# Cross-attention residual add moved from the Vector engine into the PSUM accumulation, with the x2 evacuation and LN3 statistics reworked

A Trainium2 kernel in raw Bass, reviewed for correctness before it was run.

## The reference

~~~python
import numpy as np
import jax
import jax.numpy as jnp
def _softmax(x, axis=-1):
    return jax.nn.softmax(x, axis=axis)
def _gelu(x):
    return jax.nn.gelu(x, approximate=True)
def _silu(x):
    return jax.nn.silu(x)
def _sigmoid(x):
    return jax.nn.sigmoid(x)
def _layernorm(x, axis=-1, eps=1e-05):
    m = jnp.mean(x, axis=axis, keepdims=True)
    v = jnp.var(x, axis=axis, keepdims=True)
    return (x - m) / jnp.sqrt(v + eps)
def _scatter_add(tgt, idx, src, axis=0):
    return tgt.at[idx].add(src)
def _segment_sum(src, seg, n):
    return jax.ops.segment_sum(src, seg, n)
kernel_name = 'mk_decoder_preln_d1_seqx_r8_658dee'
def setup_inputs(seed: int=0):
    np.random.seed(seed)
    _w = jnp.asarray
    def _rec_inputs():
        import jax
        import jax.numpy as jnp
        _rk = jax.random.key(seed)
        x = -0.000125 + 0.9999 * jax.random.normal(jax.random.fold_in(_rk, 1), (2, 512, 128), jnp.float32)
        _lenS = 512 - jax.random.randint(jax.random.fold_in(_rk, 7), (2,), 0, max(1, 512 // 4) + 1, jnp.int32)
        _lenS2 = 32 - jax.random.randint(jax.random.fold_in(_rk, 8), (2,), 0, max(1, 32 // 4) + 1, jnp.int32)
        _ctx_768P = jax.random.normal(jax.random.fold_in(_rk, 11), (2, 16, 96), jnp.float32)
        _ctx_768c = jax.random.dirichlet(jax.random.fold_in(_rk, 511), 0.3 * jnp.ones((16,), jnp.float32), (2, 32))
        _ctx_768t = jnp.einsum('bsk,bkd->bsd', _ctx_768c, _ctx_768P)
        _ctx_768t = _ctx_768t * jax.lax.rsqrt(jnp.mean(jnp.square(_ctx_768t)) + 1e-12) * 0.953939
        ctx_768 = 0.00272024 + 0.999456 * (_ctx_768t + 0.3 * jax.random.normal(jax.random.fold_in(_rk, 611), (2, 32, 96), jnp.float32))
        return (x, ctx_768)
    x, ctx_768 = _rec_inputs()
    def _L0_attn_setup():
        import jax, jax.numpy as jnp
        import numpy as np
        N_HEAD = 16
        NEG_BIG = 10000000000.0
        key = jax.random.key(seed)
        k1, k2, k3 = jax.random.split(key, 3)
        B, T, D = (2, 256, 128)
        x = jax.random.normal(k1, (B, T, D), dtype=jnp.float32)
        W_attn = jax.random.normal(k2, (D, 3 * D), dtype=jnp.float32) * 0.02
        b_attn = jnp.zeros((3 * D,), dtype=jnp.float32)
        W_proj = jax.random.normal(k3, (D, D), dtype=jnp.float32) * 0.02
        b_proj = jnp.zeros((D,), dtype=jnp.float32)
        return {'x': x, 'W_attn': W_attn, 'b_attn': b_attn, 'W_proj': W_proj, 'b_proj': b_proj}
    _L0_attn_all = _L0_attn_setup()
    _L0_attn_in = {k: v for k, v in _L0_attn_all.items() if k in ('W_attn', 'b_attn', 'W_proj', 'b_proj')}
    del _L0_attn_all
    def _L0_xattn_setup():
        import jax, jax.numpy as jnp
        import numpy as np
        B, N, M = (8, 512, 77)
        Q_DIM, CTX_DIM = (128, 96)
        H, D = (16, 64)
        INNER = H * D
        key = jax.random.key(seed)
        ks = jax.random.split(key, 7)
        x = jax.random.normal(ks[0], (B, N, Q_DIM), dtype=jnp.float32)
        context = jax.random.normal(ks[1], (B, M, CTX_DIM), dtype=jnp.float32)
        Wq = jax.random.normal(ks[2], (Q_DIM, INNER), dtype=jnp.float32) * Q_DIM ** (-0.5)
        Wk = jax.random.normal(ks[3], (CTX_DIM, INNER), dtype=jnp.float32) * CTX_DIM ** (-0.5)
        Wv = jax.random.normal(ks[4], (CTX_DIM, INNER), dtype=jnp.float32) * CTX_DIM ** (-0.5)
        Wo = jax.random.normal(ks[5], (INNER, Q_DIM), dtype=jnp.float32) * INNER ** (-0.5)
        bo = jax.random.normal(ks[6], (Q_DIM,), dtype=jnp.float32) * 0.01
        return {'x': x, 'context': context, 'Wq': Wq, 'Wk': Wk, 'Wv': Wv, 'Wo': Wo, 'bo': bo}
    _L0_xattn_all = _L0_xattn_setup()
    _L0_xattn_in = {k: v for k, v in _L0_xattn_all.items() if k in ('Wq', 'Wk', 'Wv', 'Wo', 'bo')}
    del _L0_xattn_all
    def _L0_ffn_setup():
        import jax, jax.numpy as jnp
        import numpy as np
        S, B, H, I, E = (64, 2, 128, 352, 8)
        key = jax.random.key(seed)
        ks = jax.random.split(key, 5)
        return {'hidden_states': jax.random.normal(ks[0], (S, B, H), dtype=jnp.float32), 'router_w': jax.random.normal(ks[1], (E, H), dtype=jnp.float32) * 0.02, 'gate_w': jax.random.normal(ks[2], (E, I, H), dtype=jnp.float32) * 0.02, 'up_w': jax.random.normal(ks[3], (E, I, H), dtype=jnp.float32) * 0.02, 'down_w': jax.random.normal(ks[4], (E, H, I), dtype=jnp.float32) * 0.02}
    _L0_ffn_all = _L0_ffn_setup()
    _L0_ffn_in = {k: v for k, v in _L0_ffn_all.items() if k in ('router_w', 'gate_w', 'up_w', 'down_w')}
    del _L0_ffn_all
    return {'x': x, 'ctx_768': ctx_768, 'L0_attn_W_attn': _L0_attn_in['W_attn'], 'L0_attn_b_attn': _L0_attn_in['b_attn'], 'L0_attn_W_proj': _L0_attn_in['W_proj'], 'L0_attn_b_proj': _L0_attn_in['b_proj'], 'L0_xattn_Wq': _L0_xattn_in['Wq'], 'L0_xattn_Wk': _L0_xattn_in['Wk'], 'L0_xattn_Wv': _L0_xattn_in['Wv'], 'L0_xattn_Wo': _L0_xattn_in['Wo'], 'L0_xattn_bo': _L0_xattn_in['bo'], 'L0_ffn_router_w': _L0_ffn_in['router_w'], 'L0_ffn_gate_w': _L0_ffn_in['gate_w'], 'L0_ffn_up_w': _L0_ffn_in['up_w'], 'L0_ffn_down_w': _L0_ffn_in['down_w']}
def reference(x, ctx_768, L0_attn_W_attn, L0_attn_b_attn, L0_attn_W_proj, L0_attn_b_proj, L0_xattn_Wq, L0_xattn_Wk, L0_xattn_Wv, L0_xattn_Wo, L0_xattn_bo, L0_ffn_router_w, L0_ffn_gate_w, L0_ffn_up_w, L0_ffn_down_w):
    import jax
    import jax.numpy as jnp
    def _L0_attn_ref(x, W_attn, b_attn, W_proj, b_proj):
        import jax, jax.numpy as jnp
        import numpy as np
        N_HEAD = 16
        NEG_BIG = 10000000000.0
        B, T, D = x.shape
        H = N_HEAD
        dh = D // H
        qkv = x @ W_attn + b_attn
        q, k, v = jnp.split(qkv, 3, axis=-1)
        q = q.reshape(B, T, H, dh).transpose(0, 2, 1, 3)
        k = k.reshape(B, T, H, dh).transpose(0, 2, 1, 3)
        v = v.reshape(B, T, H, dh).transpose(0, 2, 1, 3)
        w = jnp.einsum('bhqd,bhkd->bhqk', q, k)
        w = w / jnp.sqrt(jnp.float32(dh))
        bias = jnp.tril(jnp.ones((T, T), dtype=w.dtype))
        w = w * bias - NEG_BIG * (1.0 - bias)
        w = jax.nn.softmax(w, axis=-1)
        a = jnp.einsum('bhqk,bhkd->bhqd', w, v)
        a = a.transpose(0, 2, 1, 3).reshape(B, T, D)
        return a @ W_proj + b_proj
    def _L0_xattn_ref(x, context, Wq, Wk, Wv, Wo, bo):
        import jax, jax.numpy as jnp
        import numpy as np
        B, N, M = (8, 512, 77)
        Q_DIM, CTX_DIM = (128, 96)
        H, D = (16, 64)
        INNER = H * D
        scale = D ** (-0.5)
        def heads(t):
            b, s, _ = t.shape
            return t.reshape(b, s, H, D).transpose(0, 2, 1, 3)
        q = heads(x @ Wq)
        k = heads(context @ Wk)
        v = heads(context @ Wv)
        scores = jnp.einsum('bhid,bhjd->bhij', q, k) * scale
        attn = jax.nn.softmax(scores, axis=-1)
        out = jnp.einsum('bhij,bhjd->bhid', attn, v)
        out = out.transpose(0, 2, 1, 3).reshape(x.shape[0], x.shape[1], INNER)
        return out @ Wo + bo
    def _L0_ffn_ref(hidden_states, router_w, gate_w, up_w, down_w):
        import jax, jax.numpy as jnp
        import numpy as np
        S, B, H, I, E = (64, 2, 128, 352, 8)
        router_logits = jnp.einsum('sbh,eh->sbe', hidden_states, router_w)
        routing_indices = jnp.argmax(router_logits, axis=-1)
        out = jnp.zeros_like(hidden_states)
        for e in range(E):
            mask = (routing_indices == e)[..., None]
            xe = jnp.where(mask, hidden_states, 0.0)
            g = jnp.einsum('sbh,ih->sbi', xe, gate_w[e])
            u = jnp.einsum('sbh,ih->sbi', xe, up_w[e])
            ye = jnp.einsum('sbi,hi->sbh', jax.nn.silu(g) * u, down_w[e])
            out = out + jnp.where(mask, ye, 0.0)
        return out
    x = x + _L0_attn_ref(_layernorm(x, axis=-1), L0_attn_W_attn, L0_attn_b_attn, L0_attn_W_proj, L0_attn_b_proj)
    x = x + _L0_xattn_ref(_layernorm(x, axis=-1), ctx_768, L0_xattn_Wq, L0_xattn_Wk, L0_xattn_Wv, L0_xattn_Wo, L0_xattn_bo)
    x = x + _L0_ffn_ref(_layernorm(x, axis=-1), L0_ffn_router_w, L0_ffn_gate_w, L0_ffn_up_w, L0_ffn_down_w)
    return x
_drawn_inputs = setup_inputs
def setup_inputs(seed=0):
    import zlib
    import numpy as np
    out = dict(_drawn_inputs(seed))
    spreads = {'L0_attn_b_attn': (0.0, 0.425), 'L0_attn_b_proj': (0.0, 0.1)}
    factors = {'L0_attn_W_attn': 8.0,
     'L0_attn_W_proj': 3.21,
     'L0_xattn_bo': 6.196,
     'L0_ffn_router_w': 7.184,
     'L0_ffn_gate_w': 6.902,
     'L0_ffn_up_w': 6.842,
     'L0_ffn_down_w': 6.835}
    for name, (base, spread) in spreads.items():
        noise = np.random.default_rng([zlib.crc32(name.encode()), seed]).standard_normal(out[name].shape)
        drawn = base * np.exp(spread * noise) if base else spread * noise
        out[name] = jnp.asarray(drawn.astype(out[name].dtype))
    for name, factor in factors.items():
        out[name] = (out[name] * factor).astype(out[name].dtype)
    return out
~~~

## The kernel before

This version passed the check below.

Parts that the change does not touch are left out, as marked.

~~~python
from contextlib import ExitStack
import concourse.bass as bass
from concourse import mybir
F32 = mybir.dt.float32
BF16 = mybir.dt.bfloat16
I32 = mybir.dt.int32
ALU = mybir.AluOpType
ACT = mybir.ActivationFunctionType
AX = mybir.AxisListType
P = 128
B, T, D = 2, 512, 128
QT = T // P
NT = B * QT
H, DH = 16, 8
GH = 4
NG = B * H // GH
GPB = H // GH
SC = 9 * DH
MP = 2
SA = SC + MP
VW = 32
CT, CW = 32, 96
XH, XD = 16, 64
XC = XH * XD // P
XS = XH * CT
E, I = 8, 352
IC = 3
IR = I - 2 * P
PW = 2 * D + 1
RR = 32
STRIPS = P // RR
NU = (NT * P + E * (RR - 1)) // RR
NS = -(-NU // STRIPS)
READS = ((0, 1), (1, 3), (3, 6), (6, NS))
FILLS = 5
WARM_AGAIN = 3
WARM_LATER = 20
WARM = 12
YB = 4
EPS = 1e-5
LN3_LAG = 4
TA = 5
ROUND = float(1 << 23)
UNITS = 12
KU = 2 * QT
CONST_W = 3 * P + NS * STRIPS + E + NT
# ... lines 47 to 52 left out
def decoder_layer(nc, x, ctx_t, w_attn, b_attn_qk, b_attn_v, w_proj, b_proj, wq_t, wk, wv, wo, bo,
# ... lines 54 to 56 left out
    with ExitStack() as ctx:
        def sb(name, shape, dt=F32):
            return ctx.enter_context(nc.sbuf_tensor(name, shape, dt))
        def sem(name):
            return ctx.enter_context(nc.semaphore(name))
        q_parts_dram = nc.dram_tensor("q_parts_dram", (B, 3, DH, H, T), BF16, kind="Internal").ap()
        k_parts_dram = nc.dram_tensor("k_parts_dram", (B, 5, DH, H, T), BF16, kind="Internal").ap()
        routed_dram = nc.dram_tensor("routed_dram", (NS * P, PW), F32, kind="Internal").ap()
# ... lines 65 to 129 left out
        a_sb = sb("a_sb", [P, B, XS])
        bm_sb = sb("bm_sb", [P, B, 4, D])
        attn_t = xn[:, 0:QT, :].rearrange("p t d -> p (t d)")
        xn2 = xn[:, QT:NT, :]
        xn2_t = xn_t
        xn3_t = sb("xn3_t", [P, P])
        x1 = sb("x1", [P, NT, D])
        xm = sb("xm", [P, 2, XH])
        xe = sb("xe", [P, 2, XS])
        xp = sb("xp", [P, 2, XS])
        xs_sum = sb("xs_sum", [P, 2, XH])
        xp_t = sb("xp_t", [P, 2, XS])
        row = sb("row", [P, NT, PW])
        xn3, x2 = row[:, :, 0:D], row[:, :, D:2 * D]
        row_token = row[:, :, 2 * D].bitcast(I32)
        logit_max = sb("logit_max", [P, NT])
# ... lines 146 to 167 left out
        warm_act = sb("warm_act", [P, 1])
        ps = ctx.enter_context(nc.psum_tensor("ps", [P, 8, T], F32))
        names = """x0_in x1_in warm_ready ln1_sums w_attn_in bias_in const_in ctx_in wkv_in wqo_in proj_in xbias_in
            router_in experts_in const_ready ones_ready dve_chain pool_chain ln1_stats rstd1
            xn_ready xn_tr xn_t_ready qk_mm v_mm v_ready full_ready hi_ready rest_ready mid_ready
            low_ready parts_out0 parts_out1 stack0_first stack0_in stack1_first stack1_in ones_in
            kt_mm kt_read vt_mm vt_read kv_blk_zero a_mm a_read bm_mm bm_read unit_ready unit_read
            mparts_ready m_tr m_t_ready m_rows_even m_rows_odd st_ready exp_done masked pv_done
            o_copied o_tr attn_ready attn_tr attn_t_ready x1_mm x1_ready ln2_stats xn2_ready xn2_tr
            xn2_t_ready xs_mm ln2_sums ln3_sums xmax_ready xsum_ready xsub_ready xexp_done
            xinv_ready xp_ready xp_tr xp_t_ready x2_mm x2_ready ln3_stats xn3_ready xn3_tr
            xn3_t_ready logits_mm chosen_ready counts_mm slot_ready experts_known zero_ready
            zero_out scattered routed_in0 routed_in1 routed_in2 routed_in3 routed_tr routed_t_ready
            gate_mm up_mm silu_done hidden_ready hidden_tr hidden_t_ready y_mm y_ready out_done0
            out_done1 out_done2 out_done3 units_counted beyond_found old_slots beyond_chosen
            shift_known units_placed unit_batch_known bm_ready rstd2 rstd3 vg_ready xb_ready
            gate_up_copied down_copied last_down_copied""".split()
        s = {n: sem(n) for n in names}
        block = ctx.enter_context(nc.Block())
        def bank(n):
            return ps[:, n, :]
        def logits(lo, hi):
            return bank(5 if lo < TA else 1)[:, lo * E:hi * E]
        S_BANK = (0, 1)
        ST_BANK = (2, 4)
        O_BANK = 6
        MISC = 7
        PREP_BANK = (0, 6)
        def tile_offsets(engine, which, n, most):
            registers = [engine.alloc_register(f"offset{which}_{n}_{j}") for j in range(STRIPS)]
            engine.load(registers, unit_expert[0:1, which, STRIPS * n:STRIPS * (n + 1)])
            return [engine.snap(reg, donate=True, min_val=0, max_val=most) for reg in registers]
        @block.sync
        def _(sp):
            sp.dma_start(x_sb[:, 0:QT, :], x[0].rearrange("(t p) d -> p t d", p=P)).then_inc(s["x0_in"], 16)
            sp.dma_start(cst[:], consts).then_inc(s["const_in"], 16)
            sp.dma_start(w_attn_sb[:], w_attn).then_inc(s["w_attn_in"], 16)
            sp.dma_start(x_sb[:, QT:NT, :], x[1].rearrange("(t p) d -> p t d", p=P)).then_inc(s["x1_in"], 16)
            sp.dma_start(ctx_sb[:], ctx_t).then_inc(s["ctx_in"], 16)
            sp.dma_start(wk_sb, wk).then_inc(s["wkv_in"], 16)
            sp.dma_start(wv_sb, wv).then_inc(s["wkv_in"], 16)
            sp.dma_start(wq_sb, wq_t.rearrange("(c p) d -> p c d", p=P)).then_inc(s["wqo_in"], 16)
            sp.dma_start(wo_sb, wo.rearrange("(c p) d -> p c d", p=P)).then_inc(s["wqo_in"], 16)
            def max_rows(i):
                sp.wait_ge(s["m_t_ready"], i + 1)
                for c in range(MP):
                    sp.dma_start(qs[SC + c:SC + c + 1, GH * i:GH * (i + 1), :],
                                 m_t[GH * c:GH * (c + 1), :]).then_inc(s["m_rows_odd" if i % 2 else "m_rows_even"], 16)
            for b in range(B):
                out_sem = s[f"parts_out{b}"]
                for p, ready in enumerate(("hi_ready", "mid_ready", "low_ready")):
                    for w, dst in ((0, q_parts_dram), (1, k_parts_dram)):
                        sp.wait_ge(s[ready], 2 * b + w + 1)
                        if w == 1 and p < 2:
                            sp.dma_start(dst[b, p:p + 4:3].rearrange("c d h t -> (d h) c t"),
                                         part[:, w, p, b, :].unsqueeze(1).to_broadcast([P, 2, T])).then_inc(out_sem, 16)
                        else:
                            sp.dma_start(dst[b, p], part[:, w, p, b, :]).then_inc(out_sem, 16)
                sp.wait_ge(out_sem, 16 * 6)
# ... lines 227 to 254 left out
        def _(act):
            def copy(dst, src):
                return nc.scalar.activation(dst, src, ACT.Copy)
            act.dma_start(b_qk_sb[:], b_attn_qk).then_inc(s["bias_in"], 16)
            act.dma_start(b_v_sb[:], b_attn_v.partition_broadcast(P)).then_inc(s["bias_in"], 16)
            act.wait_ge(s["warm_ready"], 1)
            nc.scalar.activation(warm_act[:], warm[:, 0:1], ACT.Exp)
            def transposed(b):
                act.wait_ge(s["xn_tr"], b + 1)
                copy(xn_t[:, b, :], bank(b)).then_inc(s["xn_t_ready"], 1)
            def qk_parts(b):
                act.wait_ge(s["bias_in"], 32)
# ... lines 267 to 273 left out
                for w in range(2):
                    act.wait_ge(s["rest_ready"], 2 * b + w + 1)
                    copy(part[:, w, 1, b, :], rest[:, w, b, :]).then_inc(s["mid_ready"], 1)
            def context(w, product, read, blk):
                act.wait_ge(s["kv_blk_zero"], 2)
                act.wait_ge(s[product], 1)
                for half in range(2):
                    rows = slice(64 * half, 64 * half + 64)
                    copy(blk[rows, :, :, half, :], ps[rows, 4 + w, :].rearrange("p (c b j) -> p c b j", c=XC, b=B))\
                        .then_inc(s[read], 1)
            transposed(0)
# ... lines 285 to 296 left out
            for n in range(2):
                act.wait_ge(s["a_mm"], n + 1)
                copy(a_sb[:, :, n * 256:(n + 1) * 256].rearrange("p b (c j) -> p b c j", c=4),
                     ps[:, 2 + n, :].rearrange("p (c b j) -> p b c j", c=4, b=B)).then_inc(s["a_read"], 1)
            def o_copy(i):
                act.wait_ge(s["pv_done"], QT * (i + 1))
                if i >= 1:
                    act.wait_ge(s["o_tr"], i)
                copy(o_sb[:, :], bank(O_BANK)).then_inc(s["o_copied"], 1)
            def m_copy(i):
                act.wait_ge(s["m_tr"], i + 1)
                if i >= 1:
                    act.wait_ge(s["m_rows_even" if i % 2 else "m_rows_odd"], 16 * MP * ((i - 1) // 2 + 1))
                copy(m_t[:, :], bank(MISC)[0:MP * GH, 0:T // 2].bitcast(BF16)).then_inc(s["m_t_ready"], 1)
            def exps(i, kt):
                for pair in range(2):
                    u = KU * i + 2 * kt + pair
                    act.wait_ge(s["st_ready"], u + 1)
                    if i >= 1:
                        act.wait_ge(s["pv_done"], QT * (i - 1) + kt + 1)
                    bk = ST_BANK[pair]
                    nc.scalar.activation(probs[:, kt, 2 * pair:2 * pair + 2, kt * P:T],
                                         ps[:, bk:bk + 2, kt * P:T], ACT.Exp,
                                         scale=float(DH) ** -0.5).then_inc(s["exp_done"], 1)
            m_copy(0)
            act.wait_ge(s["bm_mm"], 1)
            copy(bm_sb[:].rearrange("p b c d -> p (b c d)"),
                 ps[:, 4:6, :].rearrange("p a n -> p (a n)")).then_inc(s["bm_read"], 1)
            for i in range(NG):
                exps(i, 0)
                if i >= 1:
                    o_copy(i - 1)
                if i + 1 < NG:
                    m_copy(i + 1)
                for kt in range(1, QT):
                    exps(i, kt)
            o_copy(NG - 1)
            def norm3(t):
                act.wait_ge(s["rstd3"], t + 1)
                nc.scalar.activation(xn3[:, t, :], x2[:, t, :], ACT.Identity, scale=rstd3[:, t:t + 1],
                                     bias=shift3[:, t:t + 1]).then_inc(s["xn3_ready"], 1)
            def st_d(t):
                act.wait_ge(s["xsub_ready"], t + 1)
                nc.scalar.activation(xe[:, t % 2, :], xe[:, t % 2, :], ACT.Exp,
                                     scale=float(XD) ** -0.5).then_inc(s["xexp_done"], 1)
            def st_e(t):
                act.wait_ge(s["xp_tr"], t + 1)
                if t >= 2:
                    act.wait_ge(s["x2_mm"], t - 1)
                copy(xp_t[:, t % 2, :], bank(4)).then_inc(s["xp_t_ready"], 1)
            def st_f(t):
                act.wait_ge(s["xn3_tr"], t + 1)
                if t >= 1:
                    act.wait_ge(s["logits_mm"], t)
                copy(xn3_t[:], bank(2)[:, 0:P]).then_inc(s["xn3_t_ready"], 1)
            for step in range(2, NT + 5):
                late = step >= NT + 2
                for fn, lag in ((st_d, 2), (st_e, 3), (norm3, 5), (st_f, 5)) if late else \
                        ((st_d, 2), (norm3, 5), (st_e, 3), (st_f, 5)):
                    if 0 <= step - lag < NT:
                        fn(step - lag)
                if step == 2:
                    act.wait_ge(s["attn_tr"], 2)
                    act.wait_ge(s["x1_mm"], 1)
                    copy(attn_t[:], bank(PREP_BANK[1])).then_inc(s["attn_t_ready"], 1)
                if step == QT:
                    act.wait_ge(s["xn2_tr"], 2)
                    copy(xn2_t[:, 1, :], bank(PREP_BANK[1])).then_inc(s["xn2_t_ready"], 1)
            def mx_a(n):
                act.wait_ge(s["routed_tr"], n + 1)
                if n >= 2:
                    act.wait_ge(s["up_mm"], n - 1)
                copy(routed_t[:, n % 2, :], bank(0)[:, 0:P]).then_inc(s["routed_t_ready"], 1)
            def mx_b(n):
                act.wait_ge(s["gate_mm"], n + 1)
                if n >= 2:
                    act.wait_ge(s["hidden_ready"], n - 1)
                nc.scalar.activation(act_gate[:, n % 2, :], bank(1 + n % 2)[:, 0:I], ACT.Silu)\
                    .then_inc(s["silu_done"], 1)
            def mx_c(n):
                act.wait_ge(s["hidden_tr"], n + 1)
                if n >= 2:
                    act.wait_ge(s["y_mm"], n - 1)
                copy(hidden_t[:, n % 2, 0:2, :], bank(5)[:, 0:2 * P].rearrange("p (c q) -> p c q", c=2))
                copy(hidden_t[0:IR, n % 2, 2, :], bank(5)[0:IR, 2 * P:3 * P]).then_inc(s["hidden_t_ready"], 1)
            def copy_down(n):
                if n >= 2:
                    act.wait_ge(s["y_mm"], n - 1)
                offs = tile_offsets(act, 1, n, (E - 1) * IC * D)
                for j, off in list(enumerate(offs))[1:STRIPS - 1]:
                    copy(down_unit[:, n % 2, j - 1, :], down_sb[:, bass.ds(off, IC * D)])\
                        .then_inc(s["down_copied"], 1)
            nc.scalar.activation(warm_act[:], warm[:, 0:1], ACT.Silu)
# ... lines 390 to 393 left out
            for step in range(NS + 4):
                for fn, lag in ((mx_a, 0), (mx_b, 1), (mx_c, 2)):
                    if 0 <= step - lag < NS:
                        fn(step - lag)
                if 2 <= step - 2 < NS:
                    copy_down(step - 2)
        @block.gpsimd
        def _(pool):
# ... lines 402 to 412 left out
            def inv_std(ln, b):
                pool.wait_ge(s[f"ln{ln + 1}_stats"], QT * (b + 1))
                tiles = slice(b * QT, (b + 1) * QT)
                link(nc.gpsimd.tensor_scalar(var_eps[:, ln, tiles], mv[:, ln, tiles, 1], EPS, None, ALU.add))
                nc.gpsimd.tensor_tensor(rstd[:, ln, tiles], var_eps[:, ln, tiles], neg_half[:, tiles], ALU.pow)\
                    .then_inc(s[f"rstd{ln + 1}"], 1)
# ... lines 419 to 426 left out
            pool.wait_ge(s["xbias_in"], 32)
            nc.gpsimd.tensor_tensor(xb[:], x_sb[:], b_proj_sb[:, :].unsqueeze(1).to_broadcast([P, NT, D]), ALU.add)\
                .then_inc(s["xb_ready"], 1)
            pool.wait_ge(s["bm_read"], 1)
            first_head = bm_sb[0:CT, :, 0, :]
            nc.gpsimd.tensor_tensor(first_head, first_head, bo_sb[0:CT, :].unsqueeze(1).to_broadcast([CT, B, D]),
                                    ALU.add).then_inc(s["bm_ready"], 1)
            pool.wait_ge(s["v_ready"], B)
            for i in range(NG):
# ... lines 436 to 449 left out
            def inv_std3(t):
                pool.wait_ge(s["ln3_stats"], t + 1)
                link(nc.gpsimd.tensor_scalar(var3[:, t:t + 1], mv[:, 2, t, 1:2], EPS, None, ALU.add))
                nc.gpsimd.tensor_scalar(neg_mean[:, t:t + 1], mv[:, 2, t, 0:1], -1.0, None, ALU.mult)
# ... lines 454 to 472 left out
            for t in range(NT):
                pool.wait_ge(s["xn3_ready"], t + 1)
                pool.wait_ge(s["x2_ready"], t + 1)
                pool.wait_ge(s["slot_ready"], 1 if t < TA else 2)
                nc.gpsimd.indirect_dma_start(routed_dram, bass.IndirectOffsetOnAxis(ap=slot[:, t:t + 1], axis=0),
                                             row[:, t, :], None).then_inc(s["scattered"], 16)
# ... lines 479 to 488 left out
        def _(dve):
# ... lines 490 to 495 left out
            for b in range(B):
                dve.wait_ge(s[f"x{b}_in"], 16)
                for t in range(b * QT, (b + 1) * QT):
                    v.bn_stats(stat[:, 0, t, :], x_sb[:, t, :]).then_inc(s["ln1_sums"], 1)
                for t in range(b * QT, (b + 1) * QT):
                    dve.wait_ge(s["ln1_sums"], t + 1)
                    v.bn_aggr(mv[:, 0, t, :], stat[:, 0, t, :]).then_inc(s["ln1_stats"], 1)
                if b == 0:
                    v.memset(ones_bf[:], 1.0)
# ... lines 505 to 563 left out
            def x1_add(b):
                dve.wait_ge(s["x1_mm"], b + 1)
                dve.wait_ge(s["xb_ready"], 1)
                tiles = slice(b * QT, (b + 1) * QT)
                v.tensor_tensor(x1[:, tiles, :], bank(PREP_BANK[b] + 1).rearrange("p (t d) -> p t d", t=QT),
                                xb[:, tiles, :], ALU.add).then_inc(s["x1_ready"], 1)
            def ln2_sums(b):
                dve.wait_ge(s["x1_ready"], b + 1)
                for t in range(b * QT, (b + 1) * QT):
                    v.bn_stats(stat[:, 1, t, :], x1[:, t, :]).then_inc(s["ln2_sums"], 1)
            def ln2_stats(b):
                for t in range(b * QT, (b + 1) * QT):
                    dve.wait_ge(s["ln2_sums"], t + 1)
                    v.bn_aggr(mv[:, 1, t, :], stat[:, 1, t, :]).then_inc(s["ln2_stats"], 1)
            def norm2(b):
                dve.wait_ge(s["rstd2"], b + 1)
# ... lines 580 to 582 left out
                for t in range(b * QT, (b + 1) * QT):
                    v.tensor_scalar(xn2[:, t % QT, :], x1[:, t, :], mv[:, 1, t, 0:1], rstd[:, 1, t:t + 1],
                                    ALU.subtract, ALU.mult).then_inc(s["xn2_ready"], 1)
            for i in range(NG):
# ... lines 587 to 596 left out
                if i + 2 < NG:
                    maxima(i + 2, 6, UNITS)
                    max_parts(i + 2)
                if i == NG - 2:
                    x1_add(0)
                    ln2_sums(0)
                    ln2_stats(0)
                    norm2(0)
            def heads(ap):
                return ap.rearrange("p (h j) -> p h j", h=XH)
            def over_keys(ap):
                return ap.unsqueeze(2).to_broadcast([P, XH, CT])
            def xmax(t):
                dve.wait_ge(s["xs_mm"], t + 1)
                v.tensor_reduce(xm[:, t % 2, :], heads(bank(t % 2)), AX.X, ALU.max).then_inc(s["xmax_ready"], 1)
            def xsub(t):
                dve.wait_ge(s["xmax_ready"], t + 1)
                if t >= 2:
                    dve.wait_ge(s["xp_ready"], t - 1)
                v.tensor_tensor(heads(xe[:, t % 2, :]), heads(bank(t % 2)), over_keys(xm[:, t % 2, :]),
                                ALU.subtract).then_inc(s["xsub_ready"], 1)
            def xsum(t):
                dve.wait_ge(s["xexp_done"], t + 1)
                v.tensor_reduce(xs_sum[:, t % 2, :], heads(xe[:, t % 2, :]), AX.X, ALU.add).then_inc(s["xsum_ready"], 1)
            def xinv(t):
                dve.wait_ge(s["xsum_ready"], t + 1)
                v.reciprocal(xs_sum[:, t % 2, :], xs_sum[:, t % 2, :]).then_inc(s["xinv_ready"], 1)
            def x2_add(t):
                dve.wait_ge(s["x2_mm"], t + 1)
                v.tensor_tensor(x2[:, t, :], bank(3)[:, 0:P], x1[:, t, :], ALU.add).then_inc(s["x2_ready"], 1)
            def ln3_sums(t):
                dve.wait_ge(s["x2_ready"], t + 1)
                v.bn_stats(stat[:, 2, t, :], x2[:, t, :]).then_inc(s["ln3_sums"], 1)
            def ln3_stats(t):
                dve.wait_ge(s["ln3_sums"], t + 1)
                v.bn_aggr(mv[:, 2, t, :], stat[:, 2, t, :]).then_inc(s["ln3_stats"], 1)
            xmax(0)
            xsub(0)
            attn_out(NG - 1)
            def step_work(step):
                for fn, lag in ((xsub, 2), (xmax, 1), (xsum, 2), (x2_add, 4), (xinv, 2), (ln3_sums, 4), (ln3_stats, 4)):
                    if 0 <= step - lag < NT and (step, fn) != (2, xsub):
                        fn(step - lag)
                    if (step, fn) == (3, xmax):
                        x1_add(1)
                        ln2_sums(1)
                        ln2_stats(1)
                    if (step, fn) == (4, xmax):
                        norm2(1)
            def choose(batch, lo, hi):
                dve.wait_ge(s["logits_mm"], hi)
                n = hi - lo
                lg = logits(lo, hi).rearrange("p (t e) -> p t e", t=n)
                link(v.tensor_reduce(logit_max[:, lo:hi], lg, AX.X, ALU.max))
                if n <= 2:
                    for t in range(lo, hi):
                        ranked = v.scalar_tensor_tensor(out=first[:, t], in0=lg[:, t - lo], scalar=logit_max[:, t:t + 1],
                                                        in1=first_rank, op0=ALU.is_equal, op1=ALU.mult)
                    link(ranked)
                else:
                    link(v.tensor_tensor(first[:, lo:hi], lg, logit_max[:, lo:hi].unsqueeze(2).to_broadcast([P, n, E]),
                                         ALU.is_equal))
                    link(v.tensor_tensor(first[:, lo:hi], first[:, lo:hi],
                                         first_rank.unsqueeze(1).to_broadcast([P, n, E]), ALU.mult))
                link(v.tensor_reduce(first_max[:, lo:hi], first[:, lo:hi], AX.X, ALU.max))
                v.tensor_tensor(chosen_bf[:, lo:hi], first[:, lo:hi],
                                first_max[:, lo:hi].unsqueeze(2).to_broadcast([P, n, E]), ALU.is_equal)\
                    .then_inc(s["chosen_ready"], 1)
            def counted(batch, n):
                c = bank(6 + batch)
                return c[:, 0:E], c[:, E:E + n * E].rearrange("p (t e) -> p t e", t=n)
            def over_t(ap, n):
                return ap.unsqueeze(1).to_broadcast([P, n, E])
            def slots_first():
                dve.wait_ge(s["counts_mm"], 1)
                dve.wait_ge(s["chosen_ready"], 1)
                count, rank = counted(0, TA)
                link(v.tensor_scalar(units_so_far[:, 0], count, (RR - 1) / (2.0 * RR), ROUND, ALU.add, ALU.add))
                link(v.tensor_scalar(units_new[:, 0], units_so_far[:, 0], ROUND, None, ALU.subtract))
                link(v.tensor_tensor_scan(units_end[:, 1:1 + E], units_new[:, 0], zeros_e[:], 0.0, ALU.add, ALU.add))
                start = units_end[:, 0:E]
                link(v.scalar_tensor_tensor(out=slot_e[:, 0:TA], in0=over_t(start, TA), scalar=float(RR), in1=rank,
                                            op0=ALU.mult, op1=ALU.add))
                link(v.tensor_tensor(slot_e[:, 0:TA], slot_e[:, 0:TA], chosen_bf[:, 0:TA], ALU.mult))
                link(v.tensor_reduce(slot_f[:, 0:TA], slot_e[:, 0:TA], AX.X, ALU.add))
                v.tensor_copy(slot[:, 0:TA], slot_f[:, 0:TA]).then_inc(s["slot_ready"], 1)
                link(v.tensor_tensor(old_end[:], start, units_new[:, 0], ALU.add))
            def slots_second():
                n = NT - TA
# ... lines 686 to 689 left out
                tiles = slice(TA, NT)
                v.tensor_scalar(units_so_far[:, 1], count, (RR - 1) / (2.0 * RR), ROUND, ALU.add, ALU.add)\
                    .then_inc(s["units_counted"], 1)
                v.scalar_tensor_tensor(out=beyond[:], in0=over_t(units_new[:, 0], n), scalar=float(RR), in1=rank,
# ... lines 694 to 696 left out
                v.tensor_tensor_scan(units_end[:, 1 + E:1 + 2 * E], units_new[:, 1], zeros_e[:], units_end[:, E:E + 1],
                                     ALU.add, ALU.add).then_inc(s["units_placed"], 1)
                v.scalar_tensor_tensor(out=slot_e[:, tiles], in0=over_t(old_start, n), scalar=float(RR), in1=rank,
                                       op0=ALU.mult, op1=ALU.add).then_inc(s["old_slots"], 1)
                dve.wait_ge(s["beyond_found"], 1)
                v.tensor_tensor(beyond[:], beyond[:], chosen_bf[:, tiles], ALU.mult).then_inc(s["beyond_chosen"], 1)
# ... lines 703 to 708 left out
                link(v.scalar_tensor_tensor(out=beyond[:], in0=beyond[:], scalar=float(RR), in1=over_t(shift[:], n),
                                            op0=ALU.mult, op1=ALU.mult))
                link(v.tensor_tensor(slot_e[:, tiles], slot_e[:, tiles], beyond[:], ALU.add))
                link(v.tensor_reduce(slot_f[:, tiles], slot_e[:, tiles], AX.X, ALU.add))
                v.tensor_copy(slot[:, tiles], slot_f[:, tiles]).then_inc(s["slot_ready"], 1)
            for step in range(2, NT + LN3_LAG):
# ... lines 715 to 780 left out
        def _(pe):
            def mm(o, lhs, rhs, start=True, stop=True):
                return nc.tensor.matmul(o, lhs, rhs, start=start, stop=stop)
            pe.wait_ge(s["warm_ready"], 1)
# ... lines 785 to 793 left out
            def qkv(b):
                pe.wait_ge(s["w_attn_in"], 16)
                pe.wait_ge(s["xn_t_ready"], b + 1)
                for w in range(2):
                    if b >= 1:
                        pe.wait_ge(s["hi_ready"], w + 1)
                    mm(bank(2 + w), w_attn_sb[:, w * D:(w + 1) * D], xn_t[:, b, :]).then_inc(s["qk_mm"], 1)
                for t in range(QT):
                    last = mm(bank(6 + b)[:, t * D:(t + 1) * D], xn_t[:, b, t * P:(t + 1) * P],
# ... lines 803 to 857 left out
            def scores_t(i, kt, pair):
                if kt == 0 and pair == 0:
                    pe.wait_ge(s["m_rows_odd" if i % 2 else "m_rows_even"], 16 * MP * (i // 2 + 1))
                u = KU * i + 2 * kt + pair
                if u >= 2:
# ... lines 863 to 902 left out
            def attn_transposes(b):
# ... lines 904 to 906 left out
                for t in range(QT):
                    last = nc.tensor.transpose(bank(PREP_BANK[b])[:, t * P:(t + 1) * P],
                                               attn[:, b * QT + t].rearrange("p h d -> p (h d)"), ident)
                last.then_inc(s["attn_tr"], 1)
            def project(b):
                pe.wait_ge(s["proj_in"], 16)
                pe.wait_ge(s["attn_t_ready"], b + 1)
                for t in range(QT):
                    last = mm(bank(PREP_BANK[b] + 1)[:, t * P:(t + 1) * P], attn_t[:, t * P:(t + 1) * P], w_proj_sb[:])
                last.then_inc(s["x1_mm"], 1)
            def xn2_transposes(b):
                for t in range(QT):
                    pe.wait_ge(s["xn2_ready"], b * QT + t + 1)
                    last = nc.tensor.transpose(bank(PREP_BANK[b])[:, t * P:(t + 1) * P], xn2[:, t, :], ident)
                last.then_inc(s["xn2_tr"], 1)
            def cross_scores(t):
                pe.wait_ge(s["xn2_t_ready"], t // QT + 1)
                if t >= 2:
                    pe.wait_ge(s["xsub_ready"], t - 1)
                mm(bank(t % 2), xn2_t[:, t // QT, (t % QT) * P:(t % QT + 1) * P], a_sb[:, t // QT, :])\
                    .then_inc(s["xs_mm"], 1)
            for i in range(NG):
# ... lines 929 to 942 left out
                    if kt == 0 and i + 1 < NG:
                        max_transposes(i + 1)
                    if kt == 1 and i >= 1:
                        o_transposes(i - 1)
                    if i + 2 < NG:
                        scores(i + 2, 3 * kt + 2, 3 * kt + 3)
                    if (i, kt) == (NG - 2, 0):
                        attn_transposes(0)
                    if (i, kt) == (NG - 2, 1):
                        project(0)
                    if (i, kt) == (NG - 1, 0):
                        xn2_transposes(0)
                    if (i, kt) == (NG - 1, 2):
                        cross_scores(0)
            cross_scores(1)
            weighted(NG - 1, QT - 1)
            o_transposes(NG - 1)
            attn_transposes(1)
            pe.wait_ge(s["exp_done"], KU * NG)
            def st_e(t):
                pe.wait_ge(s["xp_ready"], t + 1)
                if t >= 1:
                    pe.wait_ge(s["xp_t_ready"], t)
                for c in range(4):
                    last = nc.tensor.transpose(bank(4)[:, c * P:(c + 1) * P], xp[:, t % 2, c * P:(c + 1) * P], ident)
                last.then_inc(s["xp_tr"], 1)
            def st_e2(t):
                pe.wait_ge(s["xp_t_ready"], t + 1)
                if t == 0:
                    pe.wait_ge(s["bm_ready"], 1)
                if t >= 1:
                    pe.wait_ge(s["x2_ready"], t)
                for c in range(4):
                    last = mm(bank(3)[:, 0:D], xp_t[:, t % 2, c * P:(c + 1) * P], bm_sb[:, t // QT, c, :],
                              start=(c == 0), stop=(c == 3))
                last.then_inc(s["x2_mm"], 1)
            def st_f(t):
                pe.wait_ge(s["xn3_ready"], t + 1)
                if t >= 1:
                    pe.wait_ge(s["xn3_t_ready"], t)
                nc.tensor.transpose(bank(2)[:, 0:P], xn3[:, t, :], ident).then_inc(s["xn3_tr"], 1)
            def st_f2(t):
                pe.wait_ge(s["xn3_t_ready"], t + 1)
                if t == 0:
                    pe.wait_ge(s["router_in"], 16)
                if t == TA:
                    pe.wait_ge(s["xsub_ready"], NT)
                mm(logits(t, t + 1), xn3_t[:], router_sb[:]).then_inc(s["logits_mm"], 1)
            def counts(batch, lo, hi):
                o = bank(6 + batch)
                if batch == 0:
                    pe.wait_ge(s["xn2_t_ready"], B)
                    pe.wait_ge(s["x1_ready"], B)
                started = []
                def add(place, lhs, t, stop=False):
                    started.append(1)
                    return mm(o[:, place * E:(place + 1) * E], lhs, chosen_bf[:, t, :], start=len(started) == 1, stop=stop)
                for t in range(lo):
                    add(0, unit_share[:], t)
                    for k in range(hi - lo):
                        add(1 + k, ones_bf[:], t)
                pe.wait_ge(s["chosen_ready"], batch + 1)
                for t in range(lo, hi):
                    add(0, unit_share[:], t)
                for t in range(lo, hi):
                    for before in range(lo, t):
                        add(1 + t - lo, ones_bf[:], before)
                    last = add(1 + t - lo, before_bf, t, stop=t == hi - 1)
                last.then_inc(s["counts_mm"], 1)
            for step in range(2, NT + 5):
                late = step >= NT + 2
                for fn, lag in ((st_e, 3), (st_e2, 3), (st_f, 5), (st_f2, 5)) if late else \
                        ((st_e, 3), (cross_scores, 0), (st_f, 5), (st_e2, 3), (st_f2, 5)):
                    if 0 <= step - lag < NT and (step, fn) != (QT, cross_scores):
                        fn(step - lag)
                    if (step, fn) == (TA + 5, st_f2):
                        counts(0, 0, TA)
                    if (step, fn) == (2, cross_scores):
                        project(1)
                    if (step, fn) == (QT, st_e):
                        xn2_transposes(1)
                    if (step, fn) == (QT, st_e2):
                        cross_scores(QT)
            counts(1, TA, NT)
# ... lines 1027 to 1033 left out
            for _ in range(WARM_LATER):
                mm(bank(0), warm[:, 0:P], warm[:])
            def mx_a(n):
                for c, (n0, _) in enumerate(READS):
                    if n == n0:
                        pe.wait_ge(s[f"routed_in{c}"], 16)
                if n >= 1:
                    pe.wait_ge(s["routed_t_ready"], n)
                nc.tensor.transpose(bank(0)[:, 0:P], routed[:, n, 0:D], ident).then_inc(s["routed_tr"], 1)
            def mx_b(n):
                off = first_gate_up[n]
                pe.wait_ge(s["routed_t_ready"], n + 1)
                pe.wait_ge(s["gate_up_copied"], (STRIPS - 1) * (n + 1))
                for start, base, name, free in ((0, 1, "gate_mm", "silu_done"), (I, 3, "up_mm", "hidden_ready")):
                    if n >= 2:
                        pe.wait_ge(s[free], n - 1)
                    mm(bank(base + n % 2)[0:RR, 0:I], routed_t[:, n % 2, 0:RR], gate_up_sb[:, bass.ds(off + start, I)])
                    for j in range(1, STRIPS):
                        strip = slice(RR * j, RR * (j + 1))
                        last = mm(bank(base + n % 2)[strip, 0:I], routed_t[:, n % 2, strip],
                                  gate_up_unit[:, n % 2, j - 1, start:start + I])
                    last.then_inc(s[name], 1)
# ... lines 1056 to 1086 left out
def kernel(**inputs):
# ... lines 1088 to 1128 left out
    for name, v in arrays.items():
        v = _np.ascontiguousarray(v)
        feed[f"in_{name}"] = v
        args[name] = nc.dram_tensor(f"in_{name}", v.shape, _mybir.dt.from_np(v.dtype), kind="ExternalInput").ap()
    out = nc.dram_tensor("out_0", (B, T, D), F32, kind="ExternalOutput").ap()
# ... lines 1134 to 1137 left out
~~~

## The change

The change takes the `x2 = x1 + cross-attention` addition off the busy Vector engine. TensorE first multiplies `x1` by the identity into PSUM and then accumulates the four output-projection products on top, so PSUM holds the finished `x2`. ScalarE copies `x2` into `row`, while VectorE takes the LN3 statistics straight from PSUM. Bank 3 is split into two alternating 128-column halves so that the next tile can start before the previous one has been read.

~~~diff
--- before.py
+++ after.py
@@ -191,8 +191,10 @@
         S_BANK = (0, 1)
         ST_BANK = (2, 4)
         O_BANK = 6
         MISC = 7
+        def x2_ps(t):
+            return bank(3)[:, (t % 2) * P:(t % 2 + 1) * P]
         PREP_BANK = (0, 6)
         def tile_offsets(engine, which, n, most):
             registers = [engine.alloc_register(f"offset{which}_{n}_{j}") for j in range(STRIPS)]
             engine.load(registers, unit_expert[0:1, which, STRIPS * n:STRIPS * (n + 1)])
@@ -330,10 +332,14 @@
                     m_copy(i + 1)
                 for kt in range(1, QT):
                     exps(i, kt)
             o_copy(NG - 1)
+            def x2_copy(t):
+                act.wait_ge(s["x2_mm"], t + 1)
+                copy(x2[:, t, :], x2_ps(t)).then_inc(s["x2_ready"], 1)
             def norm3(t):
                 act.wait_ge(s["rstd3"], t + 1)
+                act.wait_ge(s["x2_ready"], t + 1)
                 nc.scalar.activation(xn3[:, t, :], x2[:, t, :], ACT.Identity, scale=rstd3[:, t:t + 1],
                                      bias=shift3[:, t:t + 1]).then_inc(s["xn3_ready"], 1)
             def st_d(t):
                 act.wait_ge(s["xsub_ready"], t + 1)
@@ -350,10 +356,10 @@
                     act.wait_ge(s["logits_mm"], t)
                 copy(xn3_t[:], bank(2)[:, 0:P]).then_inc(s["xn3_t_ready"], 1)
             for step in range(2, NT + 5):
                 late = step >= NT + 2
-                for fn, lag in ((st_d, 2), (st_e, 3), (norm3, 5), (st_f, 5)) if late else \
-                        ((st_d, 2), (norm3, 5), (st_e, 3), (st_f, 5)):
+                for fn, lag in ((st_d, 2), (st_e, 3), (x2_copy, 4), (norm3, 5), (st_f, 5)) if late else \
+                        ((st_d, 2), (x2_copy, 4), (norm3, 5), (st_e, 3), (st_f, 5)):
                     if 0 <= step - lag < NT:
                         fn(step - lag)
                 if step == 2:
                     act.wait_ge(s["attn_tr"], 2)
@@ -620,22 +626,19 @@
                 v.tensor_reduce(xs_sum[:, t % 2, :], heads(xe[:, t % 2, :]), AX.X, ALU.add).then_inc(s["xsum_ready"], 1)
             def xinv(t):
                 dve.wait_ge(s["xsum_ready"], t + 1)
                 v.reciprocal(xs_sum[:, t % 2, :], xs_sum[:, t % 2, :]).then_inc(s["xinv_ready"], 1)
-            def x2_add(t):
+            def ln3_sums(t):
                 dve.wait_ge(s["x2_mm"], t + 1)
-                v.tensor_tensor(x2[:, t, :], bank(3)[:, 0:P], x1[:, t, :], ALU.add).then_inc(s["x2_ready"], 1)
-            def ln3_sums(t):
-                dve.wait_ge(s["x2_ready"], t + 1)
-                v.bn_stats(stat[:, 2, t, :], x2[:, t, :]).then_inc(s["ln3_sums"], 1)
+                v.bn_stats(stat[:, 2, t, :], x2_ps(t)).then_inc(s["ln3_sums"], 1)
             def ln3_stats(t):
                 dve.wait_ge(s["ln3_sums"], t + 1)
                 v.bn_aggr(mv[:, 2, t, :], stat[:, 2, t, :]).then_inc(s["ln3_stats"], 1)
             xmax(0)
             xsub(0)
             attn_out(NG - 1)
             def step_work(step):
-                for fn, lag in ((xsub, 2), (xmax, 1), (xsum, 2), (x2_add, 4), (xinv, 2), (ln3_sums, 4), (ln3_stats, 4)):
+                for fn, lag in ((xsub, 2), (xmax, 1), (xsum, 2), (ln3_sums, 4), (xinv, 2), (ln3_stats, 4)):
                     if 0 <= step - lag < NT and (step, fn) != (2, xsub):
                         fn(step - lag)
                     if (step, fn) == (3, xmax):
                         x1_add(1)
@@ -966,16 +969,19 @@
                 for c in range(4):
                     last = nc.tensor.transpose(bank(4)[:, c * P:(c + 1) * P], xp[:, t % 2, c * P:(c + 1) * P], ident)
                 last.then_inc(s["xp_tr"], 1)
             def st_e2(t):
+                pe.wait_ge(s["x1_ready"], t // QT + 1)
+                if t >= 2:
+                    pe.wait_ge(s["x2_ready"], t - 1)
+                    pe.wait_ge(s["ln3_sums"], t - 1)
+                mm(x2_ps(t), ident, x1[:, t, :], start=True, stop=False)
                 pe.wait_ge(s["xp_t_ready"], t + 1)
                 if t == 0:
                     pe.wait_ge(s["bm_ready"], 1)
-                if t >= 1:
-                    pe.wait_ge(s["x2_ready"], t)
                 for c in range(4):
-                    last = mm(bank(3)[:, 0:D], xp_t[:, t % 2, c * P:(c + 1) * P], bm_sb[:, t // QT, c, :],
-                              start=(c == 0), stop=(c == 3))
+                    last = mm(x2_ps(t), xp_t[:, t % 2, c * P:(c + 1) * P], bm_sb[:, t // QT, c, :],
+                              start=False, stop=(c == 3))
                 last.then_inc(s["x2_mm"], 1)
             def st_f(t):
                 pe.wait_ge(s["xn3_ready"], t + 1)
                 if t >= 1:
~~~

## The check

The check is the build for the chip, then a run in the instruction-level simulator with its race detector on. The run must end, and the outputs must be finite and agree with the reference within bounds. The ways it can end:

A. it passes
B. a data race: two accesses to the same memory (SBUF, PSUM or DRAM) that nothing orders, a PSUM bank conflict among them
C. a semaphore race: a wait that different increments can meet, or an increment or clear that is not ordered with a wait and can change what the wait sees
D. deadlock or hang: instructions wait on each other for ever, whether the build finds the cycle, the simulator stops, or the run times out
E. NaN or inf turns up in an output or on the way
F. wrong values: finite, but they differ from the reference by more than the check allows
G. a read of memory that was never written or still holds another tile's data, or an access out of bounds
H. the build refuses the kernel: no space, an operand or instruction that the hardware rules do not allow, or a check of the builder such as low-precision accumulation
I. the chip stops the program with an error

## The review, before the run

**Bank 3, the main risk.** `x2_ps(t)` is `bank(3)[:, (t % 2) * P:(t % 2 + 1) * P]`. Both halves are in one 2 KiB bank and span all 128 partitions. The writer is PE (five matmuls in `st_e2`). The readers are ACT (`x2_copy`) and DVE (`ln3_sums`).

The old code held PE back with `pe.wait_ge(s["x2_ready"], t)`, so tile t-1 had been read before tile t was written. The new waits are `x2_ready >= t-1` and `ln3_sums >= t-1`. They cover only tile t-2, the same half. The bytes are safe, but the bank is not.

Other paths could still order `st_e2(t)` after the reads of t-1:
- At PE step t+3, `cross_scores(t+3)` waits for `xsub_ready >= t+2`, which is `xsub(t+1)`, the first DVE item of step t+3. `ln3_sums(t-1)` comes later in that DVE step, after `xmax` and `xsum`. There is no order.
- - `st_f(t-2)` waits for `xn3_ready >= t-1`, which on DVE covers tile t-2 only.
- `st_e(t)` waits for `xp_t_ready >= t`, which is ACT step t+2. `x2_copy(t-1)` is in ACT step t+3. There is no order.
- The later wait `xp_t_ready >= t+1` comes after the identity matmul. In normal steps it orders the four products after `x2_copy(t-1)`, but it says nothing about DVE. In the late order `st_e(7)` precedes `x2_copy(6)`, so not even that holds.

At t=1 no new reader wait applies at all. `x2_mm = 1` releases `x2_copy(0)` and `ln3_sums(0)`, while PE may write columns 128:256 of bank 3. Overlap is also plausible in time: after `xsub(t+1)`, DVE runs two 512-column reductions before `bn_stats`, while PE runs one 512-column fp32 matmul, a transpose and then the bank 3 matmuls.

In addition, `x2_copy(t)` and `ln3_sums(t)` both wait only for `x2_mm >= t+1`. They may read the same bank together. The Trainium skill's PSUM page says any two engines on one bank and quadrant collide, disjoint columns and read against read included.

The earlier code respects banks. `logits` moves its second batch from bank 5 to bank 1 although its columns are already disjoint (`lo * E:hi * E`), and `counted` uses `bank(6 + batch)`.

**Accumulation flags.** The identity matmul has `start=True` and the four products `start=False`. The start clears written-bits across the whole bank, but group t-1 is complete in PE order and no other matmul enters bank 3 between the five. Data in the other half survives. Safe.

**Bank 3 hand-over.** `pe.wait_ge(s["exp_done"], KU * NG)` precedes the first `st_e2`. Safe.

**x1 read by PE.** `x1_ready >= t // QT + 1` matches one increment per batch from `x1_add`. Safe.

**x2 in `row`.** ACT writes it once per tile. `norm3` and the pool scatter both wait for `x2_ready >= t+1`. Safe.

**xp reuse.** `ln3_sums` takes `x2_add`'s place ahead of `xinv`, so `xinv(t)` still follows `x2_mm >= t-1`. The transitive order is kept.

**Counts and deadlock.** `x2_ready` gets 8 increments, now all from ACT. `ln3_sums` gets 8 from DVE. `st_e2(7)` needs 6 of each, supplied by ACT and DVE step 9, and those need only PE step 8. In the late steps `x2_copy(6)` needs `x2_mm` 7 from PE step 9. No cycle was found.

**Operands and numerics.** `x1` is fp32, and `ident` already serves fp32 transposes. VectorE and ScalarE may read fp32 PSUM. Multiplying by the identity leaves the residual essentially unchanged. Safe.

**Least trust:** the two-half use of bank 3 in `st_e2` against `ln3_sums` and `x2_copy` of the previous tile. A byte-level detector would see nothing; a bank-level one reports a conflict.

A 25%, B 67%, C 1%, D 2%, E 1%, F 2%, G 1%, H 1%, I 0%.

Forecast: B.

## The result

The version failed with a data race.

~~~text
PsumBankConflict: PSUM bank conflict (core 0): DVE READ(ps) and the earlier Activation READ(ps) both use PSUM bank 3, partitions 0-31, and nothing orders them: the earlier instruction is Activation instruction #115 and engine DVE is only synchronized with Activation instructions through #114. Two engines may not access one 2048-byte PSUM bank within the same 32-partition quadrant at the same time, reads included and whether or not their bytes overlap (here partitions 0-127 on Activation and 0-127 on DVE): the bank is one single-ported RAM per partition and the hardware does not arbitrate. On trn2 the NEFF runs to completion and NRT reports TRAINIUM_NC_ERROR_TYPE_PSUM_COLLISION (NRT_EXEC_COMPLETED_WITH_ERR, code 1004), a colliding read can return corrupted data and a colliding Activation or DVE write is mostly dropped; measured for every pairing of a PE write, an Activation read or write and a DVE read or write in one block, clean across quadrants and across banks. Order the two with a semaphore wait, or put them on different banks. (neuron-cc's scheduler fences such pairs, in a pass concourse does not run; Tile serializes the accesses to each PSUM bank.)
Prior Instruction I-443 : ACT Activation wait:S[x2_mm]>=1 out=[dt.float32@row_set+128:[[2056, 128], [1, 128]]] in=[dt.float32@ps_set+1536:[[4096, 128], [1, 128]], 0, 1, 0] func=ActivationFunctionType.Copy  update:S[x2_ready]++1
Current Instruction I-1569 : DVE BNStats wait:S[x2_mm]>=1 out=[dt.float32@stat_set+96:[[144, 128], [1, 6]]] in=[dt.float32@ps_set+1536:[[4096, 128], [1, 128]]]  update:S[ln3_sums]++1
~~~

## The repair

A later version passed the same check. Against the failing version:

~~~diff
--- before.py
+++ after.py
@@ -181,25 +181,25 @@
             gate_mm up_mm silu_done hidden_ready hidden_tr hidden_t_ready y_mm y_ready out_done0
             out_done1 out_done2 out_done3 units_counted beyond_found old_slots beyond_chosen
             shift_known units_placed unit_batch_known bm_ready rstd2 rstd3 vg_ready xb_ready
             gate_up_copied down_copied last_down_copied""".split()
         s = {n: sem(n) for n in names}
         block = ctx.enter_context(nc.Block())
         def bank(n):
             return ps[:, n, :]
         def logits(lo, hi):
-            return bank(5 if lo < TA else 1)[:, lo * E:hi * E]
+            return bank(7 if lo < TA else 1)[:, lo * E:hi * E]
         S_BANK = (0, 1)
         ST_BANK = (2, 4)
         O_BANK = 6
         MISC = 7
         def x2_ps(t):
-            return bank(3)[:, (t % 2) * P:(t % 2 + 1) * P]
+            return bank(5 if t % 2 else 3)[:, 0:P]
         PREP_BANK = (0, 6)
         def tile_offsets(engine, which, n, most):
             registers = [engine.alloc_register(f"offset{which}_{n}_{j}") for j in range(STRIPS)]
             engine.load(registers, unit_expert[0:1, which, STRIPS * n:STRIPS * (n + 1)])
             return [engine.snap(reg, donate=True, min_val=0, max_val=most) for reg in registers]
         @block.sync
         def _(sp):
             sp.dma_start(x_sb[:, 0:QT, :], x[0].rearrange("(t p) d -> p t d", p=P)).then_inc(s["x0_in"], 16)
             sp.dma_start(cst[:], consts).then_inc(s["const_in"], 16)
@@ -328,19 +328,19 @@
                 exps(i, 0)
                 if i >= 1:
                     o_copy(i - 1)
                 if i + 1 < NG:
                     m_copy(i + 1)
                 for kt in range(1, QT):
                     exps(i, kt)
             o_copy(NG - 1)
             def x2_copy(t):
-                act.wait_ge(s["x2_mm"], t + 1)
+                act.wait_ge(s["ln3_sums"], t + 1)
                 copy(x2[:, t, :], x2_ps(t)).then_inc(s["x2_ready"], 1)
             def norm3(t):
                 act.wait_ge(s["rstd3"], t + 1)
                 act.wait_ge(s["x2_ready"], t + 1)
                 nc.scalar.activation(xn3[:, t, :], x2[:, t, :], ACT.Identity, scale=rstd3[:, t:t + 1],
                                      bias=shift3[:, t:t + 1]).then_inc(s["xn3_ready"], 1)
             def st_d(t):
                 act.wait_ge(s["xsub_ready"], t + 1)
                 nc.scalar.activation(xe[:, t % 2, :], xe[:, t % 2, :], ACT.Exp,
@@ -967,36 +967,36 @@
                 if t >= 1:
                     pe.wait_ge(s["xp_t_ready"], t)
                 for c in range(4):
                     last = nc.tensor.transpose(bank(4)[:, c * P:(c + 1) * P], xp[:, t % 2, c * P:(c + 1) * P], ident)
                 last.then_inc(s["xp_tr"], 1)
             def st_e2(t):
                 pe.wait_ge(s["x1_ready"], t // QT + 1)
                 if t >= 2:
                     pe.wait_ge(s["x2_ready"], t - 1)
-                    pe.wait_ge(s["ln3_sums"], t - 1)
                 mm(x2_ps(t), ident, x1[:, t, :], start=True, stop=False)
                 pe.wait_ge(s["xp_t_ready"], t + 1)
                 if t == 0:
                     pe.wait_ge(s["bm_ready"], 1)
                 for c in range(4):
                     last = mm(x2_ps(t), xp_t[:, t % 2, c * P:(c + 1) * P], bm_sb[:, t // QT, c, :],
                               start=False, stop=(c == 3))
                 last.then_inc(s["x2_mm"], 1)
             def st_f(t):
                 pe.wait_ge(s["xn3_ready"], t + 1)
                 if t >= 1:
                     pe.wait_ge(s["xn3_t_ready"], t)
                 nc.tensor.transpose(bank(2)[:, 0:P], xn3[:, t, :], ident).then_inc(s["xn3_tr"], 1)
             def st_f2(t):
                 pe.wait_ge(s["xn3_t_ready"], t + 1)
                 if t == 0:
                     pe.wait_ge(s["router_in"], 16)
+                    pe.wait_ge(s["x1_ready"], B)
                 if t == TA:
                     pe.wait_ge(s["xsub_ready"], NT)
                 mm(logits(t, t + 1), xn3_t[:], router_sb[:]).then_inc(s["logits_mm"], 1)
             def counts(batch, lo, hi):
                 o = bank(6 + batch)
                 if batch == 0:
                     pe.wait_ge(s["xn2_t_ready"], B)
                     pe.wait_ge(s["x1_ready"], B)
                 started = []
~~~

## Which parts matter

Each of these was run through the same check:

- the repair without its part at lines 976 to 976 (from `pe.wait_ge(s["ln3_sums"], t - 1)`) of the failing version: passed the check
- the repair without its part at lines 994 to 994 (from `if t == TA:`) of the failing version: passed the check
- only the part of the repair at lines 337 to 337 (from `act.wait_ge(s["x2_mm"], t + 1)`) of the failing version: failed with a data race ("PsumBankConflict: PSUM bank conflict (core 0): PE WRITE(ps) and the earlier DVE READ(ps) both use PSUM bank 3, partitions 0-31, and nothing orders them: the earlier instruction is DVE instruction #209 and engine PE is only synchronized with DVE instructions through #207. Two engines may not access one 2048-byte PSUM bank within the same 32-partition quadrant at the same time, reads included and whether or not their bytes overlap (here partitions 0-127 on DVE and 0-127 on PE): the bank is one single-ported RAM per partition and the hardware does not arbit")
- the repair without its part at lines 190 to 190 (from `return bank(5 if lo < TA else 1)[:, lo * E:hi * E]`) of the failing version: failed with a data race ("PsumBankConflict: PSUM bank conflict (core 0): DVE READ(ps) and the earlier PE WRITE(ps) both use PSUM bank 5, partitions 0-31, and nothing orders them: the earlier instruction is PE instruction #722 and engine DVE is only synchronized with PE instructions through #721. Two engines may not access one 2048-byte PSUM bank within the same 32-partition quadrant at the same time, reads included and whether or not their bytes overlap (here partitions 0-127 on PE and 0-127 on DVE): the bank is one single-ported RAM per partition and the hardware does not arbitr")
- the repair without its part at lines 196 to 196 (from `return bank(3)[:, (t % 2) * P:(t % 2 + 1) * P]`) of the failing version: failed with a data race ("PsumBankConflict: PSUM bank conflict (core 0): PE WRITE(ps) and the earlier DVE READ(ps) both use PSUM bank 3, partitions 0-31, and nothing orders them: the earlier instruction is DVE instruction #209 and engine PE is only synchronized with DVE instructions through #207. Two engines may not access one 2048-byte PSUM bank within the same 32-partition quadrant at the same time, reads included and whether or not their bytes overlap (here partitions 0-127 on DVE and 0-127 on PE): the bank is one single-ported RAM per partition and the hardware does not arbit")
- only the part of the repair at lines 190 to 190 (from `return bank(5 if lo < TA else 1)[:, lo * E:hi * E]`) of the failing version: failed with a data race, as before

## Why

**The fault.** The change gives bank 3 two readers per tile. `x2_copy(t)` on ScalarE runs `act.wait_ge(s["x2_mm"], t + 1)` and copies `x2_ps(t)`. `ln3_sums(t)` on VectorE runs `dve.wait_ge(s["x2_mm"], t + 1)` and passes `x2_ps(t)` to `v.bn_stats`. One increment releases both, and neither waits for the other.

In the version before, only `x2_add` read the x2 products in bank 3. `bn_stats` read the SBUF copy and waited for `x2_ready`.

**How the message comes about.** Both instructions print `wait:S[x2_mm]>=1`, so this is tile 0. Both read from `ps_set+1536`. A bank holds 512 fp32 values, and 3 × 512 = 1536, which is bank 3, column 0, the even half. VectorE was synchronized with Activation only through #114, and the copy is #115. Both are reads of the same correct bytes; the conflict is over the single-ported bank.

**A second fault behind it.** `x2_ps` splits one bank into column halves. From tile 2 on, `st_e2(t)` waits for `x2_ready >= t-1` and `ln3_sums >= t-1`, which covers tile t-2; `st_e2(1)` waits for no reader. PE can therefore write one half while tile t-1 is read from the other half. The run with only the line 337 part shows this: the ACT/DVE pair is no longer reported, and the tool names a PE write against an earlier DVE read in bank 3. The repair without line 196 gives the same message.

**What removes the faults.**
- Line 337: `act.wait_ge(s["ln3_sums"], t + 1)` makes the copy follow the statistics read of the same tile. This orders the two readers.
- Line 196: `bank(5 if t % 2 else 3)[:, 0:P]` gives neighbouring tiles different banks. The nearest earlier x2 tile in PE's bank is then tile t-2. `x2_ready >= t-1` covers both of that tile's readers, because `x2_ready` now follows `ln3_sums`.
- Line 190: the first batch of logits moves from bank 5 to bank 7, because odd x2 tiles now use bank 5. Without it the run reports a DVE read against an earlier PE write in bank 5. The columns would overlap too: logits 0:40 against x2 0:128. Alone it changes nothing, and the run fails as before.

These lines add real order and real separation, so they cure the races.

**What is not needed.**
- Line 976: the repair passes with the `ln3_sums` wait kept. Once line 337 is in place, `x2_ready` implies it, so dropping it is tidying.
- Line 994: the repair passes without the added `x1_ready` wait. It guards bank 7, which `project(1)` writes and `x1_add(1)` reads. PE is already behind that read: `xn2_transposes(1)` at step 4 waits for `norm2(1)`, whose `rstd2` wait rests on `x1_add(1)` through the LN2 statistics, and `st_f2(0)` comes at step 5.

The identity matmul and its `start`/`stop` flags stay unchanged in the passing version, so they are not at fault.

**Not settled.** The tile of the PE/DVE conflict (#209) is not counted out here. Dropping the parts at 976 and 994 together was not run. Keeping both tiles in bank 3, with line 337 and a PE wait for `x2_ready >= t`, should also order every access, but that was not run and would give up the overlap of tiles.

## On a chip

Yes, whenever the two accesses coincide: the Trainium skill's PSUM page reports that a ScalarE read and a VectorE read of one bank and quadrant raise `PSUM_COLLISION`, end the run with status 1004 and mostly return wrong data, and that a PE write against a reader collides as well. Both reads here are released by the same `x2_mm` increment, so they can overlap; how often they would is not shown, since this kernel was not run on a chip.

## The review in hindsight

The forecast of B was right. The step that decided it was counting the accesses by bank and not by byte: "`x2_copy(t)` and `ln3_sums(t)` both wait only for `x2_mm >= t+1`. They may read the same bank together." That is the very pair the tool printed.

The main argument, that the new PE waits reach only tile t-2 while tile t-1 sits in the same bank, was borne out by the run with only line 337.

The real flaw is the ranking. The read-against-read pair came last, after "In addition", and "Least trust" named only "the two-half use of bank 3 in `st_e2` against `ln3_sums` and `x2_copy` of the previous tile". The same-tile pair needs a shorter argument: two engines wait on one increment and read one bank, and at tile 0 VectorE's last wait on ScalarE before `ln3_sums(0)`, the `xexp_done` wait in `xsum(2)`, reaches only `st_d(2)`, which ScalarE issues just before `x2_copy(0)`. The 25% for A was generous once no wait between those two could be found.

## What to carry to other kernels

When a PSUM tile gains a second reader on another engine, two waits on the producer's semaphore do not order the readers; make one reader wait for the other, since reads against reads collide too. Double-buffering by columns inside one 2 KiB bank is no double-buffering between engines: alternate tiles need different banks or quadrants, or a wait that covers every reader of the tile just before. When a bank is taken for this, look up who else uses it; here the logits had to move from bank 5.
